# First full version of the five-engine DLRM tower: gathers, NOT, AND, OR and sum layers, top MLP, ordered by hand-written semaphores

A Trainium2 kernel in raw Bass, reviewed for correctness before it was run.

## The reference

~~~python
import numpy as np
import jax
import jax.numpy as jnp
def _softmax(x, axis=-1):
    return jax.nn.softmax(x, axis=axis)
def _gelu(x):
    return jax.nn.gelu(x, approximate=True)
def _silu(x):
    return jax.nn.silu(x)
def _sigmoid(x):
    return jax.nn.sigmoid(x)
def _layernorm(x, axis=-1, eps=1e-05):
    m = jnp.mean(x, axis=axis, keepdims=True)
    v = jnp.var(x, axis=axis, keepdims=True)
    return (x - m) / jnp.sqrt(v + eps)
def _scatter_add(tgt, idx, src, axis=0):
    return tgt.at[idx].add(src)
def _segment_sum(src, seg, n):
    return jax.ops.segment_sum(src, seg, n)
kernel_name = 'mk_dlrm_tower_d1_rec_r8_c0bde5'
def setup_inputs(seed: int=0):
    np.random.seed(seed)
    _w = jnp.asarray
    def _rec_inputs():
        import jax
        import jax.numpy as jnp
        _tk = jax.random.key(seed)
        dense_ctx = jax.random.normal(jax.random.fold_in(_tk, 190), (512, 16), jnp.float32)
        ids = jnp.stack([jax.random.randint(jax.random.fold_in(_tk, 200 + f), (512,), 0, v, jnp.int32) for f, v in enumerate([1000, 1000, 1250, 1000, 12500, 1000, 12500, 1250])], axis=1)
        tbl_0 = 0.05 * jax.random.normal(jax.random.fold_in(_tk, 500 + 0), (1000, 1024), jnp.float32)
        tbl_1 = 0.05 * jax.random.normal(jax.random.fold_in(_tk, 500 + 1), (1000, 1024), jnp.float32)
        tbl_2 = 0.05 * jax.random.normal(jax.random.fold_in(_tk, 500 + 2), (1250, 1024), jnp.float32)
        tbl_3 = 0.05 * jax.random.normal(jax.random.fold_in(_tk, 500 + 3), (1000, 1024), jnp.float32)
        tbl_4 = 0.05 * jax.random.normal(jax.random.fold_in(_tk, 500 + 4), (12500, 1024), jnp.float32)
        tbl_5 = 0.05 * jax.random.normal(jax.random.fold_in(_tk, 500 + 5), (1000, 1024), jnp.float32)
        tbl_6 = 0.05 * jax.random.normal(jax.random.fold_in(_tk, 500 + 6), (12500, 1024), jnp.float32)
        tbl_7 = 0.05 * jax.random.normal(jax.random.fold_in(_tk, 500 + 7), (1250, 1024), jnp.float32)
        _rk = jax.random.fold_in(_tk, 7)
        W_top1 = 0.0310087 * jax.random.normal(jax.random.fold_in(_tk, 801), (1040, 512), jnp.float32)
        W_top2 = 0.0441942 * jax.random.normal(jax.random.fold_in(_tk, 802), (512, 256), jnp.float32)
        W_top3 = 0.0625 * jax.random.normal(jax.random.fold_in(_tk, 803), (256, 1), jnp.float32)
        b_top1 = jnp.zeros((512,), jnp.float32)
        b_top2 = jnp.zeros((256,), jnp.float32)
        return (dense_ctx, ids, tbl_0, tbl_1, tbl_2, tbl_3, tbl_4, tbl_5, tbl_6, tbl_7, W_top1, b_top1, W_top2, b_top2, W_top3)
    dense_ctx, ids, tbl_0, tbl_1, tbl_2, tbl_3, tbl_4, tbl_5, tbl_6, tbl_7, W_top1, b_top1, W_top2, b_top2, W_top3 = _rec_inputs()
    def _L0_rec_setup():
        import jax, jax.numpy as jnp
        import numpy as np
        B, F, H = (1024, 8, 1024)
        def _linear_params(key, fan_in, fan_out):
            kw, kb = jax.random.split(key)
            w = jax.random.normal(kw, (fan_in, fan_out), dtype=jnp.float32) * 0.02
            b = jax.random.normal(kb, (fan_out,), dtype=jnp.float32) * 0.02
            return (w, b)
        key = jax.random.key(seed)
        ks = jax.random.split(key, 7)
        field_vectors = jax.random.normal(ks[0], (B, F, H), dtype=jnp.float32)
        Wn1, bn1 = _linear_params(ks[1], H, H)
        Wn2, bn2 = _linear_params(ks[2], H, H)
        Wa1, ba1 = _linear_params(ks[3], 2 * H, H)
        Wa2, ba2 = _linear_params(ks[4], H, H)
        Wo1, bo1 = _linear_params(ks[5], 2 * H, H)
        Wo2, bo2 = _linear_params(ks[6], H, H)
        not_idx = jnp.array([2, 3], dtype=jnp.int64)
        and_pairs = jnp.array([[0, 1], [2, 3]], dtype=jnp.int64)
        or_pairs = jnp.array([[4, 5]], dtype=jnp.int64)
        return {'field_vectors': field_vectors, 'Wn1': Wn1, 'bn1': bn1, 'Wn2': Wn2, 'bn2': bn2, 'Wa1': Wa1, 'ba1': ba1, 'Wa2': Wa2, 'ba2': ba2, 'Wo1': Wo1, 'bo1': bo1, 'Wo2': Wo2, 'bo2': bo2, 'not_idx': not_idx, 'and_pairs': and_pairs, 'or_pairs': or_pairs}
    _L0_rec_all = _L0_rec_setup()
    _L0_rec_in = {k: v for k, v in _L0_rec_all.items() if k in ('Wn1', 'bn1', 'Wn2', 'bn2', 'Wa1', 'ba1', 'Wa2', 'ba2', 'Wo1', 'bo1', 'Wo2', 'bo2', 'not_idx', 'and_pairs', 'or_pairs')}
    del _L0_rec_all
    return {'dense_ctx': dense_ctx, 'ids': ids, 'tbl_0': tbl_0, 'tbl_1': tbl_1, 'tbl_2': tbl_2, 'tbl_3': tbl_3, 'tbl_4': tbl_4, 'tbl_5': tbl_5, 'tbl_6': tbl_6, 'tbl_7': tbl_7, 'W_top1': W_top1, 'b_top1': b_top1, 'W_top2': W_top2, 'b_top2': b_top2, 'W_top3': W_top3, 'L0_rec_Wn1': _L0_rec_in['Wn1'], 'L0_rec_bn1': _L0_rec_in['bn1'], 'L0_rec_Wn2': _L0_rec_in['Wn2'], 'L0_rec_bn2': _L0_rec_in['bn2'], 'L0_rec_Wa1': _L0_rec_in['Wa1'], 'L0_rec_ba1': _L0_rec_in['ba1'], 'L0_rec_Wa2': _L0_rec_in['Wa2'], 'L0_rec_ba2': _L0_rec_in['ba2'], 'L0_rec_Wo1': _L0_rec_in['Wo1'], 'L0_rec_bo1': _L0_rec_in['bo1'], 'L0_rec_Wo2': _L0_rec_in['Wo2'], 'L0_rec_bo2': _L0_rec_in['bo2'], 'L0_rec_not_idx': _L0_rec_in['not_idx'], 'L0_rec_and_pairs': _L0_rec_in['and_pairs'], 'L0_rec_or_pairs': _L0_rec_in['or_pairs']}
def reference(dense_ctx, ids, tbl_0, tbl_1, tbl_2, tbl_3, tbl_4, tbl_5, tbl_6, tbl_7, W_top1, b_top1, W_top2, b_top2, W_top3, L0_rec_Wn1, L0_rec_bn1, L0_rec_Wn2, L0_rec_bn2, L0_rec_Wa1, L0_rec_ba1, L0_rec_Wa2, L0_rec_ba2, L0_rec_Wo1, L0_rec_bo1, L0_rec_Wo2, L0_rec_bo2, L0_rec_not_idx, L0_rec_and_pairs, L0_rec_or_pairs):
    import jax
    import jax.numpy as jnp
    def _L0_rec_ref(field_vectors, Wn1, bn1, Wn2, bn2, Wa1, ba1, Wa2, ba2, Wo1, bo1, Wo2, bo2, not_idx, and_pairs, or_pairs):
        import jax, jax.numpy as jnp
        import numpy as np
        B, F, H = (1024, 8, 1024)
        def _linear_params(key, fan_in, fan_out):
            kw, kb = jax.random.split(key)
            w = jax.random.normal(kw, (fan_in, fan_out), dtype=jnp.float32) * 0.02
            b = jax.random.normal(kb, (fan_out,), dtype=jnp.float32) * 0.02
            return (w, b)
        num_fields = field_vectors.shape[1]
        x_not = jnp.take(field_vectors, not_idx, axis=1)
        t = jnp.tanh(jax.nn.relu(x_not @ Wn1 + bn1) @ Wn2 + bn2)
        iv = field_vectors.at[:, not_idx, :].set(t)
        def pair_fuse(pairs, W1, b1, W2, b2):
            v = jnp.concatenate([jnp.take(iv, pairs[:, 0], axis=1), jnp.take(iv, pairs[:, 1], axis=1)], axis=-1)
            return jax.nn.relu(v @ W1 + b1) @ W2 + b2
        and_out = pair_fuse(and_pairs, Wa1, ba1, Wa2, ba2)
        or_out = pair_fuse(or_pairs, Wo1, bo1, Wo2, bo2)
        processed = jnp.zeros((num_fields,), dtype=field_vectors.dtype).at[and_pairs.reshape(-1)].set(1.0).at[or_pairs.reshape(-1)].set(1.0)
        remaining = 1.0 - processed
        sum_res = and_out.sum(axis=1) + or_out.sum(axis=1) + jnp.einsum('bfh,f->bh', iv, remaining)
        count = and_pairs.shape[0] + or_pairs.shape[0] + remaining.sum()
        return sum_res / count
    e = jnp.stack([tbl_0[ids[:, 0]], tbl_1[ids[:, 1]], tbl_2[ids[:, 2]], tbl_3[ids[:, 3]], tbl_4[ids[:, 4]], tbl_5[ids[:, 5]], tbl_6[ids[:, 6]], tbl_7[ids[:, 7]]], axis=1)
    z = _L0_rec_ref(e, L0_rec_Wn1, L0_rec_bn1, L0_rec_Wn2, L0_rec_bn2, L0_rec_Wa1, L0_rec_ba1, L0_rec_Wa2, L0_rec_ba2, L0_rec_Wo1, L0_rec_bo1, L0_rec_Wo2, L0_rec_bo2, L0_rec_not_idx, L0_rec_and_pairs, L0_rec_or_pairs)
    z = z.reshape(z.shape[0], -1)
    h = jnp.concatenate([z, dense_ctx], axis=1)
    h = jnp.maximum(h @ W_top1 + b_top1, 0.0)
    h = jnp.maximum(h @ W_top2 + b_top2, 0.0)
    y = h @ W_top3
    return y
_drawn_inputs = setup_inputs
def setup_inputs(seed=0):
    import zlib
    import numpy as np
    out = dict(_drawn_inputs(seed))
    spreads = {'b_top1': (0.0, 0.1), 'b_top2': (0.0, 0.1)}
    factors = {'tbl_0': 4.372,
     'tbl_1': 4.602,
     'tbl_2': 8.0,
     'tbl_3': 8.0,
     'tbl_4': 4.307,
     'tbl_5': 4.536,
     'L0_rec_Wn1': 8.0,
     'L0_rec_bn1': 8.0,
     'L0_rec_Wn2': 8.0,
     'L0_rec_bn2': 8.0,
     'L0_rec_Wa1': 2.995,
     'L0_rec_ba1': 3.97,
     'L0_rec_Wo1': 3.459,
     'L0_rec_bo1': 8.0,
     'L0_rec_Wo2': 2.676}
    for name, (base, spread) in spreads.items():
        noise = np.random.default_rng([zlib.crc32(name.encode()), seed]).standard_normal(out[name].shape)
        drawn = base * np.exp(spread * noise) if base else spread * noise
        out[name] = jnp.asarray(drawn.astype(out[name].dtype))
    for name, factor in factors.items():
        out[name] = (out[name] * factor).astype(out[name].dtype)
    return out
~~~

## The kernel

A first version; none has passed the check yet.

The kernel computes the whole tower on one core. GpSimd gathers embedding rows by computed indices, TensorE transposes them and runs every layer but the last as three float32r products (hi·hi, hi·lo, lo·hi), ScalarE applies bias and activation and rounds the high parts of the weights, and VectorE forms the low parts. Weights stream through two slots of 1024 columns, prepared ahead of TensorE. Field indices are resolved at run time: gathers that are not needed are pushed out of bounds and skipped, and `value_load` picks the NOT result or the staged tile.

~~~python
from contextlib import ExitStack
import numpy as np
import concourse.bass as bass
from concourse import mybir
F32 = mybir.dt.float32
F32R = mybir.dt.float32r
I32 = mybir.dt.int32
U32 = mybir.dt.uint32
ALU = mybir.AluOpType
ACT = mybir.ActivationFunctionType
AX = mybir.AxisListType
P = 128
B = 512
H = 1024
FIELDS = 8
VOCAB = (1000, 1000, 1250, 1000, 12500, 1000, 12500, 1250)
ROWS = sum(VOCAB)
BT = B // P
KT = H // P
QUARTERS = 4
QW = H // QUARTERS
DENSE = 16
TOP1, TOP2 = 512, 256
PICKED = 8
PAIR_ELEMENTS = 6
BIG = float(1 << 20)
CHUNK = 1024
NOT1, NOT2, AND_A, AND_B, OR, SUM, TOPA, TOPB, CHUNKS = 0, 8, 16, 32, 48, 64, 80, 84, 85
AND_AGAIN = AND_B - AND_A
G_NOT1, G_NOT2, G_AND_A, G_AND_B, G_OR, G_SUM, G_TOPA, G_TOPB = 0, 16, 32, 40, 48, 56, 64, 68
T_NOT, T_AND_A, T_AND_B, T_OR, T_REST = 0, 16, 32, 48, 64
C_BN1, C_BN2, C_BA1, C_BA2, C_BO1, C_BO2, C_BT1, C_BT2, C_W3, PARAMS = 0, 8, 16, 24, 32, 40, 48, 52, 54, 56
K_VOC, K_LAST, K_BASE, K_IOTA, K_QUARTER, K_TILE, K_STAGE, CONSTS = 0, 8, 16, 24, 32, 36, 84, 132
def constants():
    row = np.zeros(CONSTS, np.float32)
    row[K_VOC:K_VOC + 8] = VOCAB
    row[K_LAST:K_LAST + 8] = np.array(VOCAB) - 1
    row[K_BASE:K_BASE + 8] = np.cumsum((0,) + VOCAB[:-1])
    row[K_IOTA:K_IOTA + 8] = np.arange(8)
    row[K_QUARTER:K_QUARTER + 4] = np.arange(4)
    row[K_TILE:K_TILE + 48] = np.tile(np.arange(8), 6)
    row[K_STAGE:K_STAGE + 48] = [16 + (e if e < 2 else k % 2) for e in range(6) for k in range(8)]
    return np.ascontiguousarray(np.broadcast_to(row, (P, CONSTS)))
def build(nc, ids, fields, consts, params, tables, weights, dense_t, w_dense, out):
    with ExitStack() as ctx:
        def sb(name, shape, dt=F32):
            return ctx.enter_context(nc.sbuf_tensor(name, shape, dt))
        def sem(name):
            return ctx.enter_context(nc.semaphore(name))
        x = sb("x", [P, 2, 2, KT, B], F32R)
        hid = sb("hid", [P, 2, 2, KT, B], F32R)
        nt = sb("nt", [P, 18, B])
        rows = sb("rows", [P, BT, H])
        w_raw = sb("w_raw", [P, 2, CHUNK])
        w_hi = sb("w_hi", [P, 2, CHUNK], F32R)
        w_lo = sb("w_lo", [P, 2, CHUNK], F32R)
        ident = sb("ident", [P, P])
        par = sb("par", [P, PARAMS])
        con = sb("con", [P, CONSTS])
        ids_i = sb("ids_i", [P, BT, FIELDS], I32)
        fld_i = sb("fld_i", [P, PICKED], I32)
        row_id = sb("row_id", [P, BT, FIELDS])
        fld = sb("fld", [P, 2, PICKED])
        not_index = sb("not_index", [P, 2, BT], U32)
        pair_index = sb("pair_index", [P, PAIR_ELEMENTS, QUARTERS, BT], U32)
        rest_index = sb("rest_index", [P, FIELDS, BT], U32)
        is_not = sb("is_not", [P, 3, PAIR_ELEMENTS])
        source_i = sb("source_i", [P, PAIR_ELEMENTS * KT], I32)
        rest = sb("rest", [P, 3, FIELDS])
        sc = sb("sc", [P, 8])
        b_sum = sb("b_sum", [P, KT])
        y = sb("y", [P, BT])
        gemm = ctx.enter_context(nc.psum_tensor("gemm", [P, 4, B], F32))
        flip = ctx.enter_context(nc.psum_tensor("flip", [P, 4, B], F32))
        not_rows_1 = nt[:, 0:8, :].rearrange("p t b -> p (t b)").rearrange("p (a h) -> p a h", a=BT)
        rest_rows = nt[:, 8:16, :].rearrange("p t b -> p (t b)").rearrange("p (a h) -> p a h", a=BT)
        neg = nt[:, 8, 0:BT * FIELDS].rearrange("p (t f) -> p t f", t=BT)
        elem_row = nt[:, 8, 64:64 + PICKED * BT].rearrange("p (s t) -> p s t", s=PICKED)
        pick = nt[:, 9, 0:PICKED * FIELDS].rearrange("p (s f) -> p s f", s=PICKED)
        source = nt[:, 9, 128:128 + PAIR_ELEMENTS * KT].rearrange("p (e k) -> p e k", k=KT)
        work = nt[:, 10, 0:PICKED * BT * FIELDS]
        dense_raw = nt[0:DENSE, 16, :]
        w_dense_raw = nt[0:DENSE, 17, :]
        row_quarters = tables.rearrange("r (q w) -> (r q) w", q=QUARTERS)
        small_in = sem("small_in")
        params_in = sem("params_in")
        ident_done = sem("ident_done")
        index_ops = sem("index_ops")
        not_index_done = sem("not_index_done")
        index_done = sem("index_done")
        rows_in = [sem(f"rows_in{s}") for s in range(4)]
        not_rows_in = sem("not_rows_in")
        flipped = sem("flipped")
        tile_hi = sem("tile_hi")
        staged = sem("staged")
        x_ready = sem("x_ready")
        x_used = sem("x_used")
        w_in = [sem(f"w_in{s}") for s in range(2)]
        w_hi_done = sem("w_hi_done")
        w_ready = sem("w_ready")
        w_begun = sem("w_begun")
        summed = sem("summed")
        activated = sem("activated")
        hi_done = sem("hi_done")
        evacuated = sem("evacuated")
        chain = sem("chain")
        rest_added = sem("rest_added")
        rest_flipped = sem("rest_flipped")
        dense_in = sem("dense_in")
        dense_hi = sem("dense_hi")
        dense_ready = sem("dense_ready")
        y_done = sem("y_done")
        y_out = sem("y_out")
        stored = sem("stored")
        block = ctx.enter_context(nc.Block())
        def after_and_a(s):
            return 16 + (4 * 16 * BT if s < 2 else 0)
        def rows_first_pair(q):
            return 16 + 16 * BT * (q + 1)
        def rows_pair(stage, unit):
            return after_and_a(unit % 4) + 16 * BT * (2 * (stage - 1) + unit // 4 + 1)
        def rows_rest(field, bt):
            return after_and_a(bt) + 16 * BT * 4 + 16 * (field + 1)
        @block.sync
        def _(sp):
            sp.dma_start(ids_i[:], ids.rearrange("(p t) f -> p t f", p=P)).then_inc(small_in, 16)
            sp.dma_start(fld_i[:], fields).then_inc(small_in, 16)
            sp.dma_start(con[:], consts).then_inc(small_in, 16)
            for c in range(2):
                sp.dma_start(w_raw[:, c, :], weights[c]).then_inc(w_in[c], 16)
            def load(c, source_chunk, slot):
                sp.wait_ge(w_ready, c - 1)
                sp.dma_start(w_raw[:, slot, :], weights[bass.ds(source_chunk, 1)].rearrange("o p n -> (o p) n")
                             ).then_inc(w_in[slot], 16)
            with sp.Fori(0, (AND_B - 2) // 2) as i:
                for s in range(2):
                    load(2 * i + 2 + s, 2 * i + 2 + s, s)
            with sp.Fori(0, (TOPB - AND_B) // 2) as i:
                for s in range(2):
                    load(2 * i + AND_B + s, 2 * i + AND_A + s, s)
            load(TOPB, TOPB - AND_AGAIN, TOPB % 2)
            sp.wait_ge(y_out, 1)
            sp.dma_start(out.rearrange("(p t) o -> p (t o)", p=P), y[:]).then_inc(stored, 16)
            sp.wait_ge(stored, 16)
        @block.gpsimd
        def _(pool):
            nc.gpsimd.memset(ident[:], 0.0).then_inc(ident_done, 1)
            pool.wait_ge(ident_done, 1)
            nc.gpsimd.affine_select(out=ident[:], in_=ident[:], compare_op=ALU.not_equal, fill=1.0, base=0,
                                    pattern=[[-1, P]], channel_multiplier=1).then_inc(ident_done, 1)
            def gather_rows(dst, index, done):
                nc.gpsimd.indirect_dma_start(
                    out=dst, out_offset=None, in_=tables,
                    in_offset=bass.IndirectOffsetOnAxis(ap=index, axis=0),
                    bounds_check=ROWS - 1, oob_is_err=False).then_inc(done, 16)
            def gather_quarter(slot, element, q, ):
                dst = rows[:, slot, :].rearrange("p (t w) -> p t w", t=BT)
                for bt in range(BT):
                    nc.gpsimd.indirect_dma_start(
                        out=dst[:, bt, :], out_offset=None, in_=row_quarters,
                        in_offset=bass.IndirectOffsetOnAxis(ap=pair_index[:, element, q, bt:bt + 1], axis=0),
                        bounds_check=ROWS * QUARTERS - 1, oob_is_err=False).then_inc(rows_in[slot], 16)
            pool.wait_ge(not_index_done, 1)
            for bt in range(BT):
                gather_rows(rows[:, bt, :], not_index[:, 0, bt:bt + 1], rows_in[bt])
            for bt in range(BT):
                gather_rows(not_rows_1[:, bt, :], not_index[:, 1, bt:bt + 1], not_rows_in)
            pool.wait_ge(index_done, 1)
            for q in range(QUARTERS):
                for e in range(2):
                    pool.wait_ge(flipped, KT if q == 0 else T_AND_A + 2 * (2 * q - 1) + e + 1)
                    gather_quarter(e, e, q)
            for stage, t0 in ((1, T_AND_B), (2, T_OR)):
                for unit in range(8):
                    q = unit % 4
                    if unit >= 4:
                        pool.wait_ge(flipped, t0 + 2 * q + 2)
                    elif stage == 1:
                        pool.wait_ge(flipped, T_AND_A + 15 + unit if unit < 2 else KT)
                    else:
                        pool.wait_ge(flipped, T_AND_B + 8 + 2 * q + 2)
                    gather_quarter(q, 2 * stage + unit // 4, q)
            for f in range(FIELDS):
                for bt in range(BT):
                    if f == 0:
                        pool.wait_ge(flipped, T_OR + 8 + 2 * bt + 2)
                    else:
                        pool.wait_ge(rest_added, (f - 1) * BT + bt + 1)
                    gather_rows(rows[:, bt, :], rest_index[:, f, bt:bt + 1], rows_in[bt])
        @block.scalar
        def _(act):
            act.dma_start(par[:], params).then_inc(params_in, 16)
            def weight_hi(c, slot, first=False):
                act.wait_ge(w_in[slot], 16 * (c // 2) + 16 if isinstance(c, int) else (c - slot) * 8 + 16)
                if not first:
                    act.wait_ge(w_begun, c)
                nc.scalar.activation(w_hi[:, slot, :], w_raw[:, slot, :], ACT.Copy).then_inc(w_hi_done, 1)
            def through(group, bank, func, bias_col, dst=None):
                act.wait_ge(summed, group + 1)
                g = gemm[:, bank, :]
                nc.scalar.activation(g if dst is None else dst, g, func, bias=par[:, bias_col:bias_col + 1]
                                     if isinstance(bias_col, int) else par[:, bass.ds(bias_col, 1)]
                                     ).then_inc(activated, 1)
            def stage_tile(t):
                act.wait_ge(flipped, t + 1)
                if t >= T_AND_A + 2:
                    act.wait_ge(x_ready, t - 1)
                nc.scalar.activation(nt[:, 16 + t % 2, :], flip[:, t % 4, :], ACT.Copy).then_inc(staged, 1)
            weight_hi(0, 0, first=True)
            weight_hi(1, 1, first=True)
            for t in range(T_AND_A):
                act.wait_ge(flipped, t + 1)
                nc.scalar.activation(x[:, t // KT, 0, t % KT, :], flip[:, t % 4, :], ACT.Copy).then_inc(tile_hi, 1)
            act.wait_ge(params_in, 16)
            with act.Fori(0, KT // 2) as i:
                for s in range(2):
                    weight_hi(2 * i + 2 + s, s)
                    for f in range(2):
                        through(4 * i + 2 * s + f, 2 * s + f, ACT.Relu, 2 * i + (C_BN1 + s))
            for m in range(KT):
                weight_hi(NOT2 + m + 2, m % 2)
                for f in range(2):
                    through(G_NOT2 + 2 * m + f, 2 * (m % 2) + f, ACT.Tanh, C_BN2 + m, nt[:, KT * f + m, :])
                for e in range(2):
                    stage_tile(T_AND_A + 2 * m + e)
            for c0, g0, bias, nxt in ((AND_A, G_AND_A, C_BA1, T_AND_B), (AND_B, G_AND_B, C_BA1, T_OR),
                                      (OR, G_OR, C_BO1, None)):
                with act.Fori(0, 3) as j:
                    for c in range(4):
                        weight_hi(4 * j + (c0 + 2 + c), c % 2)
                    for i in range(2):
                        through(2 * j + (g0 + i), 2 * (j % 2) + i, ACT.Relu, 2 * j + (bias + i))
                if nxt is None:
                    act.wait_ge(x_ready, T_REST)
                    act.dma_start(dense_raw, dense_t).then_inc(dense_in, 16)
                    act.dma_start(w_dense_raw, w_dense).then_inc(dense_in, 16)
                for c in range(4):
                    if nxt is not None:
                        for k in range(4):
                            stage_tile(nxt + 4 * c + k)
                    weight_hi(c0 + 14 + c, c % 2)
                for i in range(2):
                    through(g0 + 6 + i, 2 + i, ACT.Relu, bias + 6 + i)
            act.wait_ge(dense_in, 32)
            act.wait_ge(summed, G_SUM)
            nc.scalar.activation(x[0:DENSE, 1, 0, 4, :], dense_raw, ACT.Copy).then_inc(dense_hi, 1)
            nc.scalar.activation(x[0:DENSE, 1, 0, 5, :], w_dense_raw, ACT.Copy).then_inc(dense_hi, 1)
            for c in range(SUM + 2, CHUNKS):
                weight_hi(c, c % 2)
                if c == TOPB:
                    break
            n_through = [G_SUM]
            for n in range(4):
                act.wait_ge(summed, G_TOPA + n + 1)
                nc.scalar.activation(gemm[:, n, :], gemm[:, n, :], ACT.Relu,
                                     bias=par[:, C_BT1 + n:C_BT1 + n + 1]).then_inc(activated, 1)
            for n in range(2):
                act.wait_ge(summed, G_TOPB + n + 1)
                nc.scalar.activation(nt[:, n, :], gemm[:, n, :], ACT.Relu,
                                     bias=par[:, C_BT2 + n:C_BT2 + n + 1]).then_inc(activated, 1)
        @block.vector
        def _(dve):
            small = [0]
            def step(instruction):
                small[0] += 1
                instruction.then_inc(index_ops, 1)
                dve.wait_ge(index_ops, small[0])
            voc, last, base, iota = (con[:, c:c + FIELDS] for c in (K_VOC, K_LAST, K_BASE, K_IOTA))
            by_bt = [v.unsqueeze(1).to_broadcast([P, BT, FIELDS]) for v in (voc, last, base)]
            dve.wait_ge(small_in, 48)
            nc.vector.tensor_copy(row_id[:], ids_i[:])
            step(nc.vector.tensor_copy(fld[:, 0, :], fld_i[:]))
            nc.vector.scalar_tensor_tensor(out=neg, in0=row_id[:], scalar=0.0, in1=by_bt[0],
                                           op0=ALU.is_lt, op1=ALU.mult)
            step(nc.vector.tensor_scalar(fld[:, 1, :], fld[:, 0, :], 0.0, float(FIELDS), ALU.is_lt, ALU.mult))
            nc.vector.tensor_tensor(row_id[:], row_id[:], neg, ALU.add)
            step(nc.vector.tensor_tensor(fld[:, 0, :], fld[:, 0, :], fld[:, 1, :], ALU.add))
            nc.vector.tensor_tensor(pick, fld[:, 0, :].unsqueeze(2).to_broadcast([P, PICKED, FIELDS]),
                                    iota.unsqueeze(1).to_broadcast([P, PICKED, FIELDS]), ALU.is_equal)
            step(nc.vector.scalar_tensor_tensor(out=row_id[:], in0=row_id[:], scalar=0.0, in1=by_bt[1],
                                                op0=ALU.max, op1=ALU.min))
            step(nc.vector.tensor_tensor(row_id[:], row_id[:], by_bt[2], ALU.add))
            by_slot = work.rearrange("p (s t f) -> p s t f", s=PICKED, t=BT)
            shape = [P, PICKED, BT, FIELDS]
            step(nc.vector.tensor_tensor(by_slot, pick.unsqueeze(2).to_broadcast(shape),
                                         row_id[:].unsqueeze(1).to_broadcast(shape), ALU.mult))
            step(nc.vector.tensor_reduce(elem_row, by_slot, AX.X, ALU.add))
            nc.vector.tensor_copy(not_index[:], elem_row[:, 0:2, :]).then_inc(not_index_done, 1)
            for j in range(2):
                nc.vector.tensor_scalar(is_not[:, j, :], fld[:, 0, 2:PICKED], fld[:, 0, j:j + 1], None, ALU.is_equal)
            step(nc.vector.tensor_scalar(sc[:, 3:4], fld[:, 0, 0:1], fld[:, 0, 1:2], None, ALU.is_equal))
            step(nc.vector.tensor_tensor(is_not[:, 2, :], is_not[:, 0, :], is_not[:, 1, :], ALU.max))
            step(nc.vector.tensor_tensor(is_not[:, 1, :], is_not[:, 2, :], is_not[:, 0, :], ALU.subtract))
            step(nc.vector.tensor_scalar(elem_row[:, 2:PICKED, :], elem_row[:, 2:PICKED, :], float(QUARTERS), None,
                                         ALU.mult))
            either = is_not[:, 2, :].unsqueeze(2).to_broadcast([P, PAIR_ELEMENTS, BT])
            step(nc.vector.scalar_tensor_tensor(out=elem_row[:, 2:PICKED, :], in0=either, scalar=BIG,
                                                in1=elem_row[:, 2:PICKED, :], op0=ALU.mult, op1=ALU.add))
            for q in range(QUARTERS):
                nc.vector.tensor_scalar(pair_index[:, :, q, :], elem_row[:, 2:PICKED, :], float(q), None, ALU.add)
            shape = [P, PAIR_ELEMENTS, KT]
            src = source
            tmp = work[:, 0:PAIR_ELEMENTS * KT].rearrange("p (e k) -> p e k", k=KT)
            tile_no = con[:, K_TILE:K_TILE + 48].rearrange("p (e k) -> p e k", k=KT)
            place = con[:, K_STAGE:K_STAGE + 48].rearrange("p (e k) -> p e k", k=KT)
            step(nc.vector.tensor_tensor(src, tile_no, place, ALU.subtract))
            step(nc.vector.tensor_tensor(src, src, is_not[:, 2, :].unsqueeze(2).to_broadcast(shape), ALU.mult))
            step(nc.vector.tensor_tensor(src, src, place, ALU.add))
            step(nc.vector.scalar_tensor_tensor(out=tmp, in0=is_not[:, 1, :].unsqueeze(2).to_broadcast(shape),
                                                scalar=float(KT), in1=src, op0=ALU.mult, op1=ALU.add))
            step(nc.vector.tensor_scalar(source_i[:].rearrange("p (e k) -> p e k", k=KT), tmp, float(B), None,
                                         ALU.mult))
            step(nc.vector.tensor_reduce(rest[:, 0, :], pick[:, 2:PICKED, :].rearrange("p s f -> p f s"), AX.X,
                                         ALU.max))
            step(nc.vector.tensor_scalar(rest[:, 0, :], rest[:, 0, :], -1.0, 1.0, ALU.mult, ALU.add))
            step(nc.vector.tensor_tensor(rest[:, 1, :], pick[:, 0, :], pick[:, 1, :], ALU.max))
            step(nc.vector.tensor_tensor(rest[:, 1, :], rest[:, 0, :], rest[:, 1, :], ALU.mult))
            step(nc.vector.tensor_tensor(rest[:, 2, :], rest[:, 0, :], rest[:, 1, :], ALU.subtract))
            both = work[:, 0:2 * FIELDS].rearrange("p (j f) -> p j f", j=2)
            step(nc.vector.tensor_tensor(both, pick[:, 0:2, :],
                                         rest[:, 0, :].unsqueeze(1).to_broadcast([P, 2, FIELDS]), ALU.mult))
            step(nc.vector.tensor_reduce(sc[:, 0:2], both, AX.X, ALU.add))
            step(nc.vector.tensor_reduce(sc[:, 2:3], rest[:, 0, :], AX.X, ALU.add))
            step(nc.vector.tensor_scalar(sc[:, 2:3], sc[:, 2:3], 3.0, None, ALU.add))
            step(nc.vector.reciprocal(sc[:, 2:3], sc[:, 2:3]))
            step(nc.vector.tensor_scalar(sc[:, 3:4], sc[:, 3:4], -1.0, 1.0, ALU.mult, ALU.add))
            step(nc.vector.tensor_tensor(sc[:, 1:2], sc[:, 1:2], sc[:, 3:4], ALU.mult))
            step(nc.vector.tensor_scalar(rest[:, 1, :], rest[:, 2, :], -BIG, BIG, ALU.mult, ALU.add))
            step(nc.vector.tensor_tensor(rest_index[:].rearrange("p f t -> p t f"), row_id[:],
                                         rest[:, 1, :].unsqueeze(1).to_broadcast([P, BT, FIELDS]), ALU.add))
            dve.wait_ge(params_in, 16)
            nc.vector.scalar_tensor_tensor(out=b_sum[:], in0=par[:, C_BA2:C_BA2 + KT], scalar=2.0,
                                           in1=par[:, C_BO2:C_BO2 + KT], op0=ALU.mult, op1=ALU.add
                                           ).then_inc(index_done, 1)
            def weight_lo(c, slot):
                dve.wait_ge(w_hi_done, c + 1)
                nc.vector.tensor_tensor(w_lo[:, slot, :], w_raw[:, slot, :], w_hi[:, slot, :].bitcast(F32),
                                        ALU.subtract).then_inc(w_ready, 1)
            def split(src, hi, lo, n, done):
                nc.vector.tensor_copy(hi, src).then_inc(hi_done, 1)
                dve.wait_ge(hi_done, n + 1)
                nc.vector.tensor_tensor(lo, src, hi.bitcast(F32), ALU.subtract).then_inc(done, 1)
            weight_lo(0, 0)
            weight_lo(1, 1)
            for t in range(T_AND_A):
                dve.wait_ge(tile_hi, t + 1)
                nc.vector.tensor_tensor(x[:, t // KT, 1, t % KT, :], flip[:, t % 4, :],
                                        x[:, t // KT, 0, t % KT, :].bitcast(F32), ALU.subtract).then_inc(x_ready, 1)
            with dve.Fori(0, KT // 2) as i:
                for s in range(2):
                    weight_lo(2 * i + 2 + s, s)
                    for f in range(2):
                        n = 4 * i + 2 * s + f
                        dve.wait_ge(activated, n + 1)
                        split(gemm[:, 2 * s + f, :], hid[:, f, 0, bass.ds(2 * i + s, 1), :].rearrange("p o b -> p (o b)"),
                              hid[:, f, 1, bass.ds(2 * i + s, 1), :].rearrange("p o b -> p (o b)"), n, evacuated)
            his = [2 * KT]
            chained = [0]
            def pair_tile(t, stage, e, k):
                place = dve.value_load(source_i[0:1, (2 * stage + e) * KT + k:(2 * stage + e) * KT + k + 1],
                                       min_val=0, max_val=17 * B)
                src = nt[:].rearrange("p t b -> p (t b)")[:, bass.ds(place, B)]
                dve.wait_ge(staged, t - T_AND_A + 1)
                if stage == 0:
                    dve.wait_ge(activated, G_NOT2 + 2 * k + 2)
                    dve.wait_ge(w_begun, NOT2 + 1)
                else:
                    dve.wait_ge(x_used, 16 * (stage - 1) + 8 * e + k + 1)
                split(src, x[:, e, 0, k, :], x[:, e, 1, k, :], his[0], x_ready)
                his[0] += 1
            for m in range(KT):
                weight_lo(NOT2 + m + 2, m % 2)
                for e in range(2):
                    pair_tile(T_AND_A + 2 * m + e, 0, e, m)
            def hidden_out(e, m, bank, n_hi, g):
                dve.wait_ge(activated, g + 1)
                split(gemm[:, bank, :], hid[:, e, 0, m, :], hid[:, e, 1, m, :], n_hi, evacuated)
            def add_hidden_out(m, bank, g):
                dve.wait_ge(activated, g + 1)
                for part in range(2):
                    nc.vector.tensor_tensor(gemm[:, bank, :], gemm[:, bank, :], hid[:, 0, part, m, :].bitcast(F32),
                                            ALU.add).then_inc(chain, 1)
                    chained[0] += 1
                    dve.wait_ge(chain, chained[0])
                split(gemm[:, bank, :], hid[:, 0, 0, m, :], hid[:, 0, 1, m, :], his[0], evacuated)
                his[0] += 1
            def pair_stage(c0, evacuate, extras):
                for n in range(16):
                    extras(n)
                    weight_lo(c0 + 2 + n, n % 2)
                    if n % 4 == 3:
                        for i in range(2):
                            evacuate(2 * (n // 4) + i)
            def first_out(m):
                hidden_out(0, m, m % 4, his[0], G_AND_A + m)
                his[0] += 1
            def second_out(m):
                add_hidden_out(m, m % 4, G_AND_B + m)
            def or_out(m):
                hidden_out(1, m, m % 4, his[0], G_OR + m)
                his[0] += 1
            def next_tiles(stage, t0):
                def extras(n):
                    if n >= 12:
                        for s in range(4 * (n - 12), 4 * (n - 12) + 4):
                            pair_tile(t0 + s, stage, s // KT, s % KT)
                return extras
            def chained_step(instruction):
                chained[0] += 1
                instruction.then_inc(chain, 1)
                dve.wait_ge(chain, chained[0])
            def rest_sums(n):
                if n < 4:
                    for k in (2 * n, 2 * n + 1):
                        chained_step(nc.vector.tensor_scalar(nt[:, k, :], nt[:, k, :], sc[:, 0:1], None, ALU.mult))
                        chained_step(nc.vector.scalar_tensor_tensor(
                            out=nt[:, k, :], in0=nt[:, KT + k, :], scalar=sc[:, 1:2], in1=nt[:, k, :],
                            op0=ALU.mult, op1=ALU.add))
                    return
                for r in range(3 * (n - 4), min(3 * (n - 4) + 3, FIELDS * BT)):
                    f, bt = r // BT, r % BT
                    dve.wait_ge(rows_in[bt], rows_rest(f, bt))
                    weight = rest[:, 2, f:f + 1]
                    if f == 0:
                        nc.vector.tensor_scalar(rest_rows[:, bt, :], rows[:, bt, :], weight, None, ALU.mult
                                                ).then_inc(rest_added, 1)
                    else:
                        dve.wait_ge(rest_added, r - BT + 1)
                        nc.vector.scalar_tensor_tensor(out=rest_rows[:, bt, :], in0=rows[:, bt, :], scalar=weight,
                                                       in1=rest_rows[:, bt, :], op0=ALU.mult, op1=ALU.add
                                                       ).then_inc(rest_added, 1)
            def rest_tile(m):
                dve.wait_ge(flipped, T_REST + m + 1)
                nc.vector.scalar_tensor_tensor(out=nt[:, m, :], in0=flip[:, m % 4, :], scalar=b_sum[:, m:m + 1],
                                               in1=nt[:, m, :], op0=ALU.add, op1=ALU.add).then_inc(rest_flipped, 1)
            def field_sum(m):
                bank = gemm[:, m % 4, :]
                dve.wait_ge(summed, G_SUM + m + 1)
                dve.wait_ge(rest_flipped, m + 1)
                chained_step(nc.vector.tensor_tensor(bank, bank, nt[:, m, :], ALU.add))
                nc.vector.tensor_scalar(x[:, 0, 0, m, :], bank, sc[:, 2:3], None, ALU.mult).then_inc(hi_done, 1)
                his[0] += 1
                dve.wait_ge(hi_done, his[0])
                nc.vector.scalar_tensor_tensor(out=x[:, 0, 1, m, :], in0=bank, scalar=sc[:, 2:3],
                                               in1=x[:, 0, 0, m, :].bitcast(F32), op0=ALU.mult, op1=ALU.subtract
                                               ).then_inc(evacuated, 1)
            pair_stage(AND_A, first_out, next_tiles(1, T_AND_B))
            pair_stage(AND_B, second_out, next_tiles(2, T_OR))
            pair_stage(OR, or_out, rest_sums)
            dve.wait_ge(dense_hi, 2)
            for n, raw in ((4, dense_raw), (5, w_dense_raw)):
                nc.vector.tensor_tensor(x[0:DENSE, 1, 1, n, :], raw, x[0:DENSE, 1, 0, n, :].bitcast(F32),
                                        ALU.subtract).then_inc(dense_ready, 1)
            for n in range(16):
                weight_lo(SUM + 2 + n, n % 2)
                if n % 4 == 0:
                    for i in range(2):
                        rest_tile(2 * (n // 4) + i)
                if n % 4 == 3:
                    for i in range(2):
                        field_sum(2 * (n // 4) + i)
            for c in range(TOPA + 2, CHUNKS):
                weight_lo(c, c % 2)
            for n in range(4):
                dve.wait_ge(activated, G_SUM + n + 1)
                split(gemm[:, n, :], x[:, 1, 0, n, :], x[:, 1, 1, n, :], his[0], evacuated)
                his[0] += 1
            dve.wait_ge(y_done, 1)
            nc.vector.tensor_copy(y[:], flip[:, 0, 0:BT]).then_inc(y_out, 1)
        @block.tensor
        def _(pe):
            def product(dst, slot, wcol, moving, k, start, stop, begins_chunk=False):
                wh, wl = w_hi[:, slot, wcol:wcol + P], w_lo[:, slot, wcol:wcol + P]
                first = nc.tensor.matmul(dst, wh, moving[:, 0, k, :], start=start, stop=False)
                if begins_chunk:
                    first.then_inc(w_begun, 1)
                nc.tensor.matmul(dst, wh, moving[:, 1, k, :], start=False, stop=False)
                return nc.tensor.matmul(dst, wl, moving[:, 0, k, :], start=False, stop=stop)
            def flip_tile(t, src, past=None):
                for bt in range(BT):
                    last = nc.tensor.transpose(flip[:, t % 4, bt * P:(bt + 1) * P], src(bt), ident[:])
                    if bt == 0 and past is not None:
                        last.then_inc(past, 1)
                last.then_inc(flipped, 1)
            def flip_not(t):
                e, k = t // KT, t % KT
                if t == 0:
                    for s in range(4):
                        pe.wait_ge(rows_in[s], 16)
                if t == KT:
                    pe.wait_ge(not_rows_in, 16 * BT)
                if t >= 4:
                    pe.wait_ge(x_ready, t - 3)
                rows_of = rows if e == 0 else not_rows_1
                flip_tile(t, lambda bt: rows_of[:, bt, k * P:(k + 1) * P])
            def quarter_tile(t, slot, k, past=None):
                part = rows[:, slot, :].rearrange("p (t w) -> p t w", t=BT)
                flip_tile(t, lambda bt: part[:, bt, (k % 2) * P:(k % 2) * P + P], past)
            def nothing(*_):
                pass
            def field_group(slot, f, moving, waits=nothing, after=nothing):
                for k in range(KT):
                    waits(k)
                    last = product(gemm[:, 2 * slot + f, :], slot, k * P, moving[:, f], k, k == 0, k == KT - 1,
                                   begins_chunk=(f == 0 and k == 0))
                    if k == KT - 1:
                        last.then_inc(summed, 1)
                    after(k)
            pe.wait_ge(ident_done, 2)
            for t in range(KT):
                flip_not(t)
            pe.wait_ge(w_ready, 1)
            field_group(0, 0, x, lambda k: pe.wait_ge(x_ready, k + 1), lambda k: flip_not(KT + k))
            field_group(0, 1, x, lambda k: pe.wait_ge(x_ready, KT + k + 1))
            pe.wait_ge(w_ready, 2)
            field_group(1, 0, x)
            field_group(1, 1, x)
            with pe.Fori(1, KT // 2) as i:
                for s in range(2):
                    pe.wait_ge(w_ready, 2 * i + (s + 1))
                    for f in range(2):
                        pe.wait_ge(evacuated, 4 * i + (2 * s + f - 3))
                        field_group(s, f, x)
            def second_layer(m, s, q, first):
                pe.wait_ge(w_ready, m + (NOT2 + 1))
                for f in range(2):
                    if first:
                        pe.wait_ge(evacuated, G_NOT2 + 2 * s + f - 3)
                    else:
                        pe.wait_ge(activated, 2 * m + (G_NOT2 + f - 3))
                    waits = (lambda k: pe.wait_ge(evacuated, 2 * k + f + 1)) if first and s == 0 else nothing
                    field_group(s, f, hid, waits)
                for e in range(2):
                    pe.wait_ge(rows_in[e], q * (16 * BT) + rows_first_pair(0))
                    if first:
                        pe.wait_ge(x_ready, T_AND_A)
                    else:
                        pe.wait_ge(staged, 2 * m + (e - 3))
                    quarter_tile(2 * s + e, e, s)
            for s in range(2):
                second_layer(s, s, 0, True)
            with pe.Fori(1, KT // 2) as i:
                for s in range(2):
                    second_layer(2 * i + s, s, i, False)
            def two_tiles(c0, moving, j, bank, bank_wait, tile_wait, after, tiles=16):
                for s in range(tiles):
                    slot, kk = (s // 4) % 2, s % 4
                    if kk == 0:
                        pe.wait_ge(w_ready, 4 * j + (c0 + s // 4 + 1))
                    tile_wait(s)
                    for i in range(2):
                        if s == 0:
                            bank_wait(i)
                        wcol = kk * 2 * P + i * P
                        dst = gemm[:, bank + i, :] if isinstance(bank, int) else \
                            gemm[:, bass.ds(bank + i, 1), :].rearrange("p o b -> p (o b)")
                        e, k = s // KT, s % KT
                        last = product(dst, slot, wcol, moving[:, e], k, s == 0, s == tiles - 1,
                                       begins_chunk=(kk == 0 and i == 0))
                        if s == tiles - 1:
                            last.then_inc(summed, 1)
                    after(s)
            def stage(c0, moving, ready, bank_wait, after_last):
                with pe.Fori(0, 3) as j:
                    two_tiles(c0, moving, j, 2 * (j % 2), lambda i: bank_wait(j, i), ready, nothing)
                two_tiles(c0, moving, 3, 2, lambda i: bank_wait(3, i), nothing, after_last)
            def flip_next(t0, pair):
                def after(s):
                    pe.wait_ge(rows_in[(s // 2) % 4], rows_pair(pair, s // 2))
                    pe.wait_ge(staged, t0 + s - 3 - T_AND_A)
                    quarter_tile(t0 + s, (s // 2) % 4, s, x_used)
                return after
            def evac_wait(g0):
                return lambda j, i: pe.wait_ge(evacuated, 2 * j + (g0 - 16 + i - 3))
            def and_a_wait(j, i):
                pe.wait_ge(activated, G_AND_A)
                if not (isinstance(j, int) and j < 2):
                    pe.wait_ge(evacuated, 2 * j + (16 + i - 3))
            stage(AND_A, x, lambda s: pe.wait_ge(x_ready, T_AND_A + 2 * (s % KT) + s // KT + 1),
                  and_a_wait, flip_next(T_AND_B, 1))
            stage(AND_B, x, lambda s: pe.wait_ge(x_ready, T_AND_B + s + 1), evac_wait(G_AND_B), flip_next(T_OR, 2))
            stage(OR, x, lambda s: pe.wait_ge(x_ready, T_OR + s + 1), evac_wait(G_OR), nothing)
            def hidden_ready(s):
                pe.wait_ge(evacuated, (G_AND_B if s < KT else G_OR) - 16 + s % KT + 1)
            def flip_rest(m):
                pe.wait_ge(rest_added, FIELDS * BT)
                if m < 4:
                    pe.wait_ge(staged, T_REST - T_AND_A)
                else:
                    pe.wait_ge(rest_flipped, m - 3)
                flip_tile(T_REST + m, lambda bt: rest_rows[:, bt, m * P:(m + 1) * P])
            for j in range(4):
                def after(s, j=j):
                    if s == 3:
                        for i in range(2):
                            flip_rest(2 * j + i)
                two_tiles(SUM, hid, j, 2 * (j % 2), lambda i, j=j: evac_wait(G_SUM)(j, i),
                          hidden_ready if j == 0 else nothing, after)
            for j in range(2):
                for s in range(KT):
                    slot, kk = (s // 4) % 2, s % 4
                    if kk == 0:
                        pe.wait_ge(w_ready, TOPA + 2 * j + s // 4 + 1)
                    if j == 0:
                        pe.wait_ge(evacuated, G_SUM - 16 + s + 1)
                    for i in range(2):
                        if s == 0 and j == 1:
                            pe.wait_ge(evacuated, G_SUM - 16 + 6 + i + 1)
                        last = product(gemm[:, 2 * j + i, :], slot, kk * 2 * P + i * P, x[:, 0], s, s == 0, False,
                                       begins_chunk=(kk == 0 and i == 0))
                if j == 0:
                    pe.wait_ge(dense_ready, 2)
                for i in range(2):
                    m = (2 * j + i) * P
                    dst = gemm[:, 2 * j + i, :]
                    d, w = x[0:DENSE, 1, :, 4, :], x[0:DENSE, 1, :, 5, m:m + P]
                    nc.tensor.matmul(dst, w[:, 0, :], d[:, 0, :], start=False, stop=False)
                    nc.tensor.matmul(dst, w[:, 0, :], d[:, 1, :], start=False, stop=False)
                    nc.tensor.matmul(dst, w[:, 1, :], d[:, 0, :], start=False, stop=True).then_inc(summed, 1)
            pe.wait_ge(w_ready, TOPB + 1)
            for s in range(TOP1 // P):
                pe.wait_ge(evacuated, G_TOPA - 16 + s + 1)
                for i in range(2):
                    last = product(gemm[:, i, :], TOPB % 2, s * 2 * P + i * P, x[:, 1], s, s == 0, s == 3)
                    if s == 3:
                        last.then_inc(summed, 1)
            for i in range(2):
                pe.wait_ge(activated, G_SUM + 4 + i + 1)
            for bt in range(BT):
                for k in range(2):
                    last = nc.tensor.matmul(flip[:, 0, bt:bt + 1], nt[:, k, bt * P:(bt + 1) * P],
                                            par[:, C_W3 + k:C_W3 + k + 1], start=(k == 0), stop=(k == 1))
            last.then_inc(y_done, 1)
def kernel(**inputs):
    import concourse.bacc as bacc
    from concourse.bass_utils import run_bass_kernel_spmd
    a = {k: np.asarray(v) for k, v in inputs.items()}
    g = {k[7:]: v for k, v in a.items() if k.startswith("L0_rec_")}
    def by_output_tile(w):
        return w.reshape(KT, P, KT, P).transpose(2, 1, 0, 3).reshape(-1, P, CHUNK)
    def by_output_pair(w):
        k, m = w.shape
        return w.reshape(k // 512, 4, P, m // 256, 256).transpose(3, 0, 2, 1, 4).reshape(-1, P, CHUNK)
    weights = np.concatenate([
        by_output_tile(g["Wn1"]), by_output_tile(g["Wn2"]), by_output_pair(g["Wa1"]), by_output_pair(g["Wo1"]),
        by_output_pair(np.concatenate([g["Wa2"], g["Wo2"]])), by_output_pair(a["W_top1"][:H]),
        by_output_pair(a["W_top2"])])
    params = np.concatenate([v.reshape(-1, P).T for v in (
        g["bn1"], g["bn2"], g["ba1"], g["ba2"], g["bo1"], g["bo2"], a["b_top1"], a["b_top2"], a["W_top3"])], axis=1)
    fields = np.concatenate([g["not_idx"].reshape(-1), g["and_pairs"].reshape(-1), g["or_pairs"].reshape(-1)])
    arrays = {
        "ids": a["ids"], "fields": np.broadcast_to(fields.astype(np.int32), (P, PICKED)), "consts": constants(),
        "params": params, "tables": np.concatenate([a[f"tbl_{f}"] for f in range(FIELDS)]), "weights": weights,
        "dense_t": a["dense_ctx"].reshape(P, BT, DENSE).transpose(2, 1, 0).reshape(DENSE, B), "w_dense": a["W_top1"][H:],
    }
    arrays = {k: np.ascontiguousarray(v) for k, v in arrays.items()}
    nc = bacc.Bacc("TRN2", target_bir_lowering=False, num_devices=1)
    aps = {k: nc.dram_tensor(k, v.shape, mybir.dt.from_np(v.dtype), kind="ExternalInput").ap()
           for k, v in arrays.items()}
    aps["out"] = nc.dram_tensor("out", (B, 1), F32, kind="ExternalOutput").ap()
    build(nc, **aps)
    return run_bass_kernel_spmd(nc, [arrays], core_ids=[0]).results[0]["out"]
~~~

## The check

The check is the build for the chip, then a run in the instruction-level simulator with its race detector on. The run must end, and the outputs must be finite and agree with the reference within bounds. The ways it can end:

A. it passes
B. a data race: two accesses to the same memory (SBUF, PSUM or DRAM) that nothing orders, a PSUM bank conflict among them
C. a semaphore race: a wait that different increments can meet, or an increment or clear that is not ordered with a wait and can change what the wait sees
D. deadlock or hang: instructions wait on each other for ever, whether the build finds the cycle, the simulator stops, or the run times out
E. NaN or inf turns up in an output or on the way
F. wrong values: finite, but they differ from the reference by more than the check allows
G. a read of memory that was never written or still holds another tile's data, or an access out of bounds
H. the build refuses the kernel: no space, an operand or instruction that the hardware rules do not allow, or a check of the builder such as low-precision accumulation
I. the chip stops the program with an error

## The review, before the run

**Space.** `x` and `hid` take 64 KiB each, `nt` 36, `rows` 16 and the three weight buffers 24: 204 KiB, plus about 2.6 KiB of small tensors. That is just under the roughly 208 KiB the Trainium skill's SBUF page calls usable. `gemm` and `flip` fill the eight PSUM banks exactly.

**Layout.** The `(p t)` batch order agrees in `ids`, `dense_t` and `out`. Chunk sources 0..68 match `by_output_tile` and `by_output_pair`. `AND_AGAIN` is 16 and sends chunks 32..47 back to Wa1.

**Gathers.** `rows_in` totals agree: 16 for the NOT rows, 64 per quarter, and `after_and_a` adds 256 for slots 0 and 1. Every wait covers all the DMAs outstanding on its semaphore. Slot reuse waits for the last use of the old contents, for example `T_AND_A + 2 * (2 * q - 1) + e + 1`. Skipped gathers leave old but written data.

**Transposes.** Tile t reuses the bank of t-4 and waits for at least `x_ready >= t-3` or `staged >= t-19`, and the last four rest tiles for `rest_flipped >= m-3`, which is safe. The two staging tiles are guarded by `act.wait_ge(x_ready, t - 1)`.

**Index arithmetic.** Dependent VectorE steps are separated by `step`, and the scratch in `nt[:, 8:11]` is dead before tanh writes there. No race found.

**Weight slots.** SP reloads `w_raw` after `w_ready >= c-1`. ScalarE rewrites `w_hi` only after `act.wait_ge(w_begun, c)`, meaning the first matmul of chunk c-1 has completed and so chunk c-2 is finished. This is safe, but it makes ScalarE wait for TensorE to enter the next chunk, so each bank wait must be checked against ScalarE's program order.

**NOT1.** `weight_hi(9)` needs `w_begun >= 9`. Chunk 8 starts with `evacuated >= 13` and then `evacuated >= 1`. Groups 12 and 13 were activated earlier in that trip, so it proceeds.

**NOT2, m = 0..6.** `weight_hi(10+m)` needs chunk 9+m begun. From layer tile 2 on, that chunk asks for `activated >= 2*m + (G_NOT2 + f - 3)`. For m = 6, chunk 15 asks for 27 and 28 have occurred. It proceeds.

**NOT2, m = 7, into AND_A: the least trusted place.**
- ScalarE runs `weight_hi(NOT2 + m + 2, m % 2)` first, with c = 17, and blocks on `w_begun >= 17`. NOT1 and NOT2 supply only 16 increments. The seventeenth is the first matmul of chunk 16, the first AND_A chunk.
- TensorE reaches that matmul only after `bank_wait(0)`, which is `and_a_wait`, whose first line is `pe.wait_ge(activated, G_AND_A)`, that is 32.
- `activated` then stands at 16 + 14 = 30. Increments 31 and 32 come from the two tanh calls of m = 7, which follow the blocked `weight_hi(17)` in ScalarE's stream.
- The other conditions of that matmul hold: `w_ready >= 17` comes from `weight_lo(16)` in trip m = 6, and `x_ready >= 17` is long met.

ScalarE therefore waits for TensorE and TensorE for ScalarE. VectorE stops behind them in `weight_lo(17)`, SP at the load of chunk 19, and GpSimd at `flipped >= 34`. Bank 0 needs only group 28 drained (`activated >= 29`) and bank 1 needs 30. Both have occurred, so `G_AND_A + i - 3` would have let AND_A begin.

**Later joins.** `evac_wait(G_AND_B)` asks for 21 at its first group, which ScalarE has already made possible. The g-3 pattern is kept there and at OR and SUM.

**Build doubts.** `through` indexes `gemm[:, bank, :]` with a loop expression `2 * (j % 2) + i`, where TensorE takes care to use `bass.ds`. `tensor_reduce` gets axis and operation by position. Either could be refused before anything runs.

**Numerics.** Dropping only lo·lo is accurate. The final layer uses plain fp32. Tanh, Relu and Copy carry ordinary error.

Chances: A 1%, B 3%, C 2%, D 75%, E 1%, F 2%, G 1%, H 14%, I 1%.

Forecast: D

## The result

The version deadlocked.

~~~text
DeadlockException: Deadlock detected!
simulate(): machine quiescent with 9 timeline(s) still parked — deadlock:
  core 0 I-1723: parked on SemWait { wait: SyncWait { sync_type: semaphore, id: 118, ant_name: Some("w_hi_done"), wait_mode: sem_ge_imm, wait_value: Some(18), wait_reg: None }, receive_overhead_ns: 7 }
  core 0 I-1725: parked on DeviceAcquire { device: Engine { engine: DVE, component: WAIT_STAGE }, role: OTHER, parts: DeviceParts { mask: 65535, mode: 0 } }
  core 0 I-309: parked on SemWait { wait: SyncWait { sync_type: semaphore, id: 111, ant_name: Some("flipped"), wait_mode: sem_ge_imm, wait_value: Some(34), wait_reg: None }, receive_overhead_ns: 8 }
  core 0 I-5076: parked on SemWait { wait: SyncWait { sync_type: semaphore, id: 119, ant_name: Some("w_ready"), wait_mode: sem_ge_reg, wait_value: None, wait_reg: Some("SP_tmp_67") }, receive_overhead_ns: 0 }
  core 0 I-5215: parked on SemWait { wait: SyncWait { sync_type: semaphore, id: 122, ant_name: Some("activated"), wait_mode: sem_ge_imm, wait_value: Some(32), wait_reg: None }, receive_overhead_ns: 12 }
  core 0 I-773: parked on SemWait { wait: SyncWait { sync_type: semaphore, id: 120, ant_name: Some("w_begun"), wait_mode: sem_ge_imm, wait_value: Some(17), wait_reg: None }, receive_overhead_ns: 8 }
  core 0 I-775: parked on DeviceAcquire { device: Engine { engine: Activation, component: WAIT_STAGE }, role: OTHER, parts: DeviceParts { mask: 65535, mode: 0 } }
  core 0 I-777: parked on DeviceAcquire { device: Engine { engine: Activation, component: WAIT_STAGE }, role: OTHER, parts: DeviceParts { mask: 65535, mode: 0 } }
  core 0 I-779: parked on DeviceAcquire { device: Engine { engine: Activation, component: WAIT_STAGE }, role: OTHER, parts: DeviceParts { mask: 65535, mode: 0 } }
  Core 0: PE waits for ACT, ACT waits for PE.
  The program has branches, so an instruction said to be still to come may never run.
  Core 0: PE is stuck at I-5215 (FusedRegOps, just before kernel.py:474): activated (Sem122) is 30 and must be >= 32. ACT I-775 (Activation, kernel.py:201) would add 1, but comes 1 instruction after I-773, where ACT is stuck; 19 more instructions would add to it.
  Core 0: ACT is stuck at I-773 (Activation, kernel.py:197): w_begun (Sem120) is 16 and must be >= 17. PE I-3472 (Matmult, kernel.py:474) would add 1, but comes 2 instructions after I-5215, where PE is stuck; 43 more instructions would add to it.
[cut]
~~~

## The repair

A later version passed the same check. Against the failing version:

~~~diff
--- before.py
+++ after.py
@@ -196,7 +196,8 @@
                     act.wait_ge(w_begun, c)
                 nc.scalar.activation(w_hi[:, slot, :], w_raw[:, slot, :], ACT.Copy).then_inc(w_hi_done, 1)
             def through(group, bank, func, bias_col, dst=None):
-                act.wait_ge(summed, group + 1)
+                if group is not None:
+                    act.wait_ge(summed, group + 1)
                 g = gemm[:, bank, :]
                 nc.scalar.activation(g if dst is None else dst, g, func, bias=par[:, bias_col:bias_col + 1]
                                      if isinstance(bias_col, int) else par[:, bass.ds(bias_col, 1)]
@@ -215,8 +216,9 @@
             with act.Fori(0, KT // 2) as i:
                 for s in range(2):
                     weight_hi(2 * i + 2 + s, s)
+                    act.wait_ge(summed, 4 * i + (2 * s + 2))
                     for f in range(2):
-                        through(4 * i + 2 * s + f, 2 * s + f, ACT.Relu, 2 * i + (C_BN1 + s))
+                        through(None, 2 * s + f, ACT.Relu, 2 * i + (C_BN1 + s))
             for m in range(KT):
                 weight_hi(NOT2 + m + 2, m % 2)
                 for f in range(2):
@@ -573,9 +575,8 @@
             def evac_wait(g0):
                 return lambda j, i: pe.wait_ge(evacuated, 2 * j + (g0 - 16 + i - 3))
             def and_a_wait(j, i):
-                pe.wait_ge(activated, G_AND_A)
-                if not (isinstance(j, int) and j < 2):
-                    pe.wait_ge(evacuated, 2 * j + (16 + i - 3))
+                pe.wait_ge(activated, 2 * j + (G_AND_A + i - 3))
+                pe.wait_ge(evacuated, 2 * j + (G_AND_A - 16 + i - 3))
             stage(AND_A, x, lambda s: pe.wait_ge(x_ready, T_AND_A + 2 * (s % KT) + s // KT + 1),
                   and_a_wait, flip_next(T_AND_B, 1))
             stage(AND_B, x, lambda s: pe.wait_ge(x_ready, T_AND_B + s + 1), evac_wait(G_AND_B), flip_next(T_OR, 2))
@@ -604,8 +605,8 @@
                     if j == 0:
                         pe.wait_ge(evacuated, G_SUM - 16 + s + 1)
                     for i in range(2):
-                        if s == 0 and j == 1:
-                            pe.wait_ge(evacuated, G_SUM - 16 + 6 + i + 1)
+                        if s == 0:
+                            pe.wait_ge(evacuated, G_TOPA - 16 + 2 * j + i - 3)
                         last = product(gemm[:, 2 * j + i, :], slot, kk * 2 * P + i * P, x[:, 0], s, s == 0, False,
                                        begins_chunk=(kk == 0 and i == 0))
                 if j == 0:
@@ -621,6 +622,8 @@
             for s in range(TOP1 // P):
                 pe.wait_ge(evacuated, G_TOPA - 16 + s + 1)
                 for i in range(2):
+                    if s == 0 and i == 1:
+                        pe.wait_ge(evacuated, G_TOPA - 16 + 2)
                     last = product(gemm[:, i, :], TOPB % 2, s * 2 * P + i * P, x[:, 1], s, s == 0, s == 3)
                     if s == 3:
                         last.then_inc(summed, 1)
~~~

## Which parts matter

Each of these was run through the same check:

- the repair without its part at lines 218 to 219 (from `for f in range(2):`) of the failing version: passed the check
- the repair without its part at lines 607 to 608 (from `if s == 0 and j == 1:`) of the failing version: passed the check
- only the part of the repair at lines 576 to 578 (from `pe.wait_ge(activated, G_AND_A)`) of the failing version: failed with a data race ("PsumBankConflict: PSUM bank conflict (core 0): PE WRITE(gemm) and the earlier Activation WRITE(gemm) both use PSUM bank 1, partitions 0-31, and nothing orders them: the earlier instruction is Activation instruction #212 and engine PE is only synchronized with Activation instructions through #211. Two engines may not access one 2048-byte PSUM bank within the same 32-partition quadrant at the same time, reads included and whether or not their bytes overlap (here partitions 0-127 on Activation and 0-127 on PE): the bank is one single-ported RAM per partitio")
- the repair without its part at lines 624 to 624 (from `last = product(gemm[:, i, :], TOPB % 2, s * 2 * P + i * P, x[:, 1], s,`) of the failing version: failed with a data race ("PsumBankConflict: PSUM bank conflict (core 0): PE WRITE(gemm) and the earlier Activation WRITE(gemm) both use PSUM bank 1, partitions 0-31, and nothing orders them: the earlier instruction is Activation instruction #212 and engine PE is only synchronized with Activation instructions through #211. Two engines may not access one 2048-byte PSUM bank within the same 32-partition quadrant at the same time, reads included and whether or not their bytes overlap (here partitions 0-127 on Activation and 0-127 on PE): the bank is one single-ported RAM per partitio")
- only the part of the repair at lines 199 to 199 (from `act.wait_ge(summed, group + 1)`) of the failing version: deadlocked, as before
- only the part of the repair at lines 607 to 608 (from `if s == 0 and j == 1:`) of the failing version: deadlocked, as before

## Why

The fault lies where the second NOT layer meets the first AND layer. Two waits there face each other across TensorE and ScalarE.

**ScalarE, in code order.** Trip m = 7 of the NOT2 loop begins with `weight_hi(NOT2 + m + 2, m % 2)`, so c = 17. `act.wait_ge(w_begun, c)` therefore asks for 17. The two tanh calls of the same trip, `through(G_NOT2 + 2 * m + f, ...)`, come after it.

**TensorE, in code order.** In the first AND_A group, `bank_wait(0)` comes after the `w_ready` and `x_ready` waits, which are met, and before the product with `begins_chunk=True`, whose first matmul increments `w_begun`. `bank_wait` is `and_a_wait`, and its first line is `pe.wait_ge(activated, G_AND_A)`, which is 32.

**The counts.** `w_begun` has 8 increments from NOT1 and 8 from NOT2, so it stands at 16. The seventeenth is the AND_A matmul behind TensorE's wait. `activated` has 16 from NOT1 and 2 from each of trips m = 0..6, so it stands at 30. The next two are the tanh calls behind ScalarE's wait.

The tool prints just this: `activated` "is 30 and must be >= 32", and `w_begun` "is 16 and must be >= 17". The others are stuck as a consequence: VectorE wants `w_hi_done` 18 in `weight_lo(17)`, and GpSimd wants `flipped` 34. SP waits on `w_ready` with a register whose value is not printed; by the code it is 18, for chunk 19.

The wait asked for more than the banks need. Banks 0 and 1 were last used by the two groups of m = 6, which are drained at `activated` 29 and 30.

**The line that removes the deadlock** is `pe.wait_ge(activated, 2 * j + (G_AND_A + i - 3))`. It asks for 29 and 30 at j = 0, both already reached, and for 31 and 32 at j = 1, when banks 2 and 3 are reused. This is a cure: each bank still waits for its own last reader. The companion `evacuated` line keeps its old values. `G_AND_A - 16` is 16, and the old condition only skipped the wait for a Python integer j below 2, while the only one ever passed is 3.

**A second fault lay behind the first.** With only that part applied, the run ended in a PSUM bank conflict on bank 1 of `gemm`. In TOPB, s = 0, TensorE waits for `G_TOPA - 16 + s + 1` = 49, which covers the split of bank 0. It then writes both banks. Bank 1 is released only at 50, and that wait comes at s = 1, after its first product.

ScalarE's stream up to the first TOPA Relu holds 207 activations and 3 DMA starts. Counted that way the n = 0 Relu is 211th and the n = 1 Relu 212th, which fits the message's "#212" and "through #211". How the tool numbers instructions is not stated.

The added `pe.wait_ge(evacuated, G_TOPA - 16 + 2)` at `s == 0 and i == 1` cures this. The repair without it failed with the same conflict.

**Parts not needed.** The repair passes without lines 218–219, and it passes without lines 607–608. For the latter, j = 1 asks for 47 and 48 as before, and j = 0 is already ordered. TensorE's `w_ready` 81 comes from `weight_lo(80)` at n = 14, after `field_sum(4)` and `field_sum(5)` at n = 11. Line 199 alone deadlocks as before, and it has an effect only when a call passes `None`.

**Not settled.** The two needed parts by themselves were not run together without the rest. Nor were the two lines within 576–578 run separately.

## On a chip

By the code, every further increment of `activated` stands behind ScalarE's wait and every further increment of `w_begun` behind TensorE's, so the chip's engines should hang too; the Trainium skill's "Debugging Trainium Hangs" lists unsatisfiable semaphore waits as a cause of hangs. The race behind it could do harm as well. TensorE could overwrite bank 1 before the n = 1 Relu or split has read it. If the accesses overlapped in time, the skill's "PSUM — Partial Sum Buffer" says such a collision is not arbitrated, raises an error and can corrupt data. No chip run is shown.

## The review in hindsight

The forecast and the cause were right. The deciding step was to list what ScalarE does first in trip m = 7 and to count both semaphores: "NOT1 and NOT2 supply only 16 increments" against `activated` at 16 + 14 = 30. The tool printed the same numbers, and the places named for VectorE and GpSimd match too; SP's wait value is not printed.

There is one real gap. The review stated that "each bank wait must be checked against ScalarE's program order", but its walk ended with "The g-3 pattern is kept there and at OR and SUM." The review shows no count of the top layers' bank waits, and data races were put at 3%. In TOPB the line `pe.wait_ge(evacuated, G_TOPA - 16 + s + 1)` gives 49 at s = 0, while the loop over `i` then writes banks 0 and 1. Bank 1 needs 50. The same arithmetic, carried two layers further, would have shown the second fault before any run.

## What to carry to other kernels

Where one engine prepares ahead for another, list each engine's next instructions in code order at every change of layer, and check that no two waits each ask for an increment placed behind the other. Compare each bank wait with the last accesses, reads and writes, that other engines make to that bank; a wait for the whole previous layer can close a cycle. After finding a deadlock, keep counting to the end of the kernel: here a PSUM bank race stood behind it. A wait that grows with the contraction step does not by itself cover every output bank written in that step.
